# A change to a kernel

A Trainium2 kernel in raw Bass. Each change is traced through the code before it is run; then its result is given, and at the end why.

## The inputs

The reference program's inputs, by name, type and shape:

~~~text
x: float32 [8, 256, 128]
ctx_1024: float32 [8, 256, 128]
mask_BxS2_ik0: int32 [8, 256]
mask_BxSxS2_fk1: float32 [8, 256, 256]
L0_attn_Wq: float32 [128, 128]
L0_attn_Wk: float32 [128, 128]
L0_attn_Wv: float32 [128, 128]
L0_attn_Wo: float32 [128, 128]
L0_xattn_Wq: float32 [128, 128]
L0_xattn_bq: float32 [128]
L0_xattn_Wk: float32 [128, 128]
L0_xattn_bk: float32 [128]
L0_xattn_Wv: float32 [128, 128]
L0_xattn_bv: float32 [128]
L0_xattn_Wo: float32 [128, 128]
L0_xattn_bo: float32 [128]
L0_ffn_w_gate: float32 [512, 128]
L0_ffn_w_up: float32 [512, 128]
L0_ffn_w_down: float32 [128, 512]
L1_attn_norm_w: float32 [4, 128]
L1_attn_norm_b: float32 [4, 128]
L1_attn_in_proj_w: float32 [4, 128, 512]
L1_attn_conv_w: float32 [4, 256, 4]
L1_attn_conv_b: float32 [4, 256]
L1_attn_xproj_w: float32 [4, 256, 96]
L1_attn_dtproj_w: float32 [4, 64, 256]
L1_attn_dtproj_b: float32 [4, 256]
L1_attn_A_log: float32 [4, 256, 16]
L1_attn_skip_D: float32 [4, 256]
L1_attn_out_proj_w: float32 [4, 256, 128]
L1_attn_fn_w: float32 [128]
L1_attn_fn_b: float32 [128]
L1_xattn_w_q: float32 [16, 128, 64]
L1_xattn_w_k: float32 [16, 128, 64]
L1_xattn_w_v: float32 [16, 128, 64]
L1_xattn_w_o: float32 [16, 64, 128]
L1_ffn_router_w: float32 [8, 128]
L1_ffn_router_b: float32 [8]
L1_ffn_expert_w: float32 [8, 128, 128]
L1_ffn_expert_b: float32 [8, 128]
~~~

## The kernel

This version passes the check below. Parts that the changes do not touch are left out, as marked.

~~~python
from contextlib import ExitStack
import concourse.bass as bass
from concourse import mybir
ALU = mybir.AluOpType
ACT = mybir.ActivationFunctionType
AX = mybir.AxisListType
F32 = mybir.dt.float32
BF16 = mybir.dt.bfloat16
I32 = mybir.dt.int32
ds = bass.ds
P = 128
B = 8
L = 256
T = B * L
NT = T // P
CH = 512
HALF = 1024
NH = 16
# ... lines 19 to 26 left out
NE = 8
class Chip:
# ... lines 29 to 32 left out
        self.made = []
    def sb(self, name, shape, dt=F32):
        return self.ctx.enter_context(self.nc.sbuf_tensor(name, shape, dt))
    def psb(self, bank):
        return self.ps[:, bank, :].bitcast(BF16)
class Stage:
    def __init__(self, chip, name):
        self.nc, self.name, self.ctx = chip.nc, name, ExitStack()
        self.whole, self.made = chip.whole, chip.made
# ... lines 42 to 46 left out
    def sb(self, name, shape, dt=F32):
        return self.ctx.enter_context(self.nc.sbuf_tensor(f"{self.name}_{name}", shape, dt))
    def sem(self, name):
        made = self.whole.enter_context(self.nc.semaphore(f"{self.name}_{name}"))
        self.made.append(made)
        return made
def constants(c):
# ... lines 54 to 61 left out
    with Stage(c, "const") as s:
        made = s.sem("made")
        with nc.Block() as block:
            @block.gpsimd
            def _(pool):
# ... lines 67 to 73 left out
                pool.affine_select(out=c.ident[:, :], in_=c.ident[:, :], compare_op=ALU.not_equal, fill=1.0,
                                   base=0, pattern=[[-1, P]], channel_multiplier=1).then_inc(made, 1)
                pool.affine_select(out=c.centre[:, :], in_=c.centre[:, :], compare_op=ALU.not_equal,
                                   fill=1.0 - 1.0 / P, base=0, pattern=[[-1, P]],
                                   channel_multiplier=1).then_inc(made, 1)
# ... lines 79 to 81 left out
def load_stage(c, g):
    nc = c.nc
    with Stage(c, "load") as s:
# ... lines 85 to 112 left out
        banks = [jobs[i:i + 4] for i in range(0, len(jobs), 4)]
        with nc.Block() as block:
# ... lines 115 to 121 left out
            def _(act):
# ... lines 123 to 129 left out
                for n in range(1, 8, 2):
                    act.wait_ge(turned, n + 1)
                    dst = c.cT if n < 4 else c.xT
                    act.activation(dst[:, (n % 4) * CH:(n % 4 + 1) * CH], c.ps[:, n % 4, :], ACT.Copy).then_inc(copied_act, 1)
# ... lines 134 to 139 left out
                for h in range(4):
                    act.wait_ge(lnv_done, h + 1)
                    act.activation(rstd[:, h * CH:(h + 1) * CH], lnv[:, h * CH:(h + 1) * CH], ACT.Exp,
                                   scale=-0.5).then_inc(rstd_done, 1)
# ... lines 144 to 188 left out
            def _(dve):
                for n in range(0, 8, 2):
                    dve.wait_ge(turned, n + 1)
                    dst = c.cT if n < 4 else c.xT
                    dve.tensor_copy(dst[:, (n % 4) * CH:(n % 4 + 1) * CH], c.ps[:, n % 4, :]).then_inc(copied_dve, 1)
                dve.wait_ge(mask_read, 16)
                dve.tensor_scalar(c.maskrow[:, :, :], mi[:, :, :], 0.0, MASKED, ALU.is_equal, ALU.mult).then_inc(mask_done, 1)
                dve.wait_ge(mask_done, 1)
                dve.tensor_reduce(c.present[:, :], c.maskrow[:, :, :], AX.X, ALU.max).then_inc(mask_done, 1)
# ... lines 198 to 200 left out
                dve.reciprocal(absent[:, :], c.present[:, :]).then_inc(mask_done, 1)
                dve.wait_ge(mask_done, 4)
                dve.tensor_tensor(c.present[:, :], c.present[:, :], absent[:, :], ALU.mult).then_inc(mask_done, 1)
                dve.wait_ge(weights_in, 16 * 13)
                for k, src in enumerate((wg[:, 0:4, :], wg[:, 4:8, :], wd[:, :])):
                    dve.tensor_reduce(part[:, k:k + 1], src, AX.XY if k < 2 else AX.X, ALU.add,
                                      apply_absolute_value=True).then_inc(sums, 1)
                for h in range(4):
                    dve.wait_ge(rstd_done, h + 1)
                    dve.tensor_tensor(c.xn[:, h * CH:(h + 1) * CH], c.ps[:, 4 + h, :], rstd[:, h * CH:(h + 1) * CH],
                                      ALU.mult).then_inc(normed, 1)
                for n in (8, 9):
                    a = n - 8
                    dve.wait_ge(turned, n + 1)
                    dve.tensor_copy(c.wqk[:, 2 * a:2 * a + 2, :], c.ps[:, n % 4, 0:2 * P]
                                    .rearrange("p (a d) -> p a d", a=2)).then_inc(step, 1)
                    dve.tensor_copy(c.wvo[:, 2 * a:2 * a + 2, :], c.ps[:, n % 4, 2 * P:4 * P]
# ... lines 218 to 225 left out
                dve.tensor_scalar(c.wmean[:, :], c.ps[:, 4, 0:3], 1.0 / (F * P), 1e-5, ALU.mult, ALU.max).then_inc(step, 1)
                dve.wait_ge(step, 3)
                dve.reciprocal(wscale[:, :], c.wmean[:, :]).then_inc(step, 1)
                dve.wait_ge(step, 4)
                for k, src in enumerate((wg[:, 0:4, :], wg[:, 4:8, :], wd[:, :])):
# ... lines 231 to 233 left out
                    dve.tensor_scalar(w, src, wscale[:, k:k + 1], ROUND, ALU.mult, ALU.add).then_inc(step, 1)
# ... lines 235 to 237 left out
                for k, dst in enumerate((wgq[:, 0:4, :], wgq[:, 4:8, :], wdq[:, :])):
# ... lines 239 to 241 left out
                    dve.tensor_scalar(dst, w, -1.0, None, ALU.max).then_inc(ternary, 1)
# ... lines 243 to 246 left out
                dve.tensor_scalar(c.bqk[:, 0:1], c.bqk[:, 0:1], 8.0 ** -0.5, None, ALU.mult).then_inc(qcopied, 1)
class Norm:
    def __init__(self, c, sq, lnv, rstd):
        self.c, self.sq, self.lnv, self.rstd = c, sq, lnv, rstd
        self.base = 4 * c.norms
        c.norms += 1
    def on_tensor(self, pe):
        c, base = self.c, self.base
        centred, squared, var_done, _, _, _, done = c.norm_sems
        for h in range(4):
            pe.matmul(c.ps[:, h, :], c.centre[:, :], c.xT[:, h * CH:(h + 1) * CH], start=True, stop=True).then_inc(centred, 1)
        for h in range(4):
            pe.wait_ge(squared, base + h + 1)
            pe.matmul(c.ps[:, 4 + h, :], c.average[:, :], self.sq[:, h * CH:(h + 1) * CH],
                      start=True, stop=True).then_inc(var_done, 1)
        pe.wait_ge(done, base + 4)
    def on_scalar(self, act):
        c, base = self.c, self.base
        centred, squared, var_done, lnv_done, rstd_done, _, _ = c.norm_sems
        for h in range(4):
            act.wait_ge(centred, base + h + 1)
            act.activation(self.sq[:, h * CH:(h + 1) * CH], c.ps[:, h, :], ACT.Square).then_inc(squared, 1)
        for h in range(4):
            act.wait_ge(var_done, base + h + 1)
            act.activation(self.lnv[:, h * CH:(h + 1) * CH], c.ps[:, 4 + h, :], ACT.Ln, bias=c.eps[:, 0:1]).then_inc(lnv_done, 1)
        for h in range(4):
            act.wait_ge(lnv_done, base + h + 1)
            act.activation(self.rstd[:, h * CH:(h + 1) * CH], self.lnv[:, h * CH:(h + 1) * CH], ACT.Exp,
                           scale=-0.5).then_inc(rstd_done, 1)
    def on_vector(self, dve):
        c, base = self.c, self.base
        _, _, _, _, rstd_done, _, done = c.norm_sems
        for h in range(4):
            dve.wait_ge(rstd_done, base + h + 1)
            dve.tensor_tensor(c.xn[:, h * CH:(h + 1) * CH], c.ps[:, h, :], self.rstd[:, h * CH:(h + 1) * CH],
                              ALU.mult).then_inc(done, 1)
        dve.wait_ge(done, base + 4)
def norm_stage(c, name, src, dst, gain=None, bias=None, add_to=None, prefetch=None, cleared=()):
    nc = c.nc
    with Stage(c, name) as s:
# ... lines 287 to 289 left out
        centred, squared, var_done, lnv_done, rstd_done, scaled, done = c.norm_sems
        base = 4 * c.norms
        c.norms += 1
        with nc.Block() as block:
            if prefetch:
                @block.sync
                def _(sp):
                    prefetch(sp)
                @block.gpsimd
                def _(pool):
                    for made in cleared:
                        pool.sem_clear(made)
            @block.tensor
            def _(pe):
                for h in range(4):
                    pe.matmul(c.ps[:, h, :], c.centre[:, :], src[:, h * CH:(h + 1) * CH],
                              start=True, stop=True).then_inc(centred, 1)
                for h in range(4):
                    pe.wait_ge(squared, base + h + 1)
                    pe.matmul(c.ps[:, 4 + h, :], c.average[:, :], sq[:, h * CH:(h + 1) * CH],
                              start=True, stop=True).then_inc(var_done, 1)
            @block.scalar
            def _(act):
                for h in range(4):
                    act.wait_ge(centred, base + h + 1)
                    act.activation(sq[:, h * CH:(h + 1) * CH], c.ps[:, h, :], ACT.Square).then_inc(squared, 1)
                for h in range(4):
                    act.wait_ge(var_done, base + h + 1)
                    act.activation(lnv[:, h * CH:(h + 1) * CH], c.ps[:, 4 + h, :], ACT.Ln,
                                   bias=c.eps[:, 0:1]).then_inc(lnv_done, 1)
                for h in range(4):
                    act.wait_ge(lnv_done, base + h + 1)
                    act.activation(rstd[:, h * CH:(h + 1) * CH], lnv[:, h * CH:(h + 1) * CH], ACT.Exp,
                                   scale=-0.5).then_inc(rstd_done, 1)
            @block.vector
            def _(dve):
                for h in range(4):
                    cols = slice(h * CH, (h + 1) * CH)
                    dve.wait_ge(rstd_done, base + h + 1)
                    if add_to is None and gain is None:
                        dve.tensor_tensor(dst[:, cols], c.ps[:, h, :], rstd[:, cols], ALU.mult).then_inc(done, 1)
                        continue
                    dve.tensor_tensor(sq[:, cols], c.ps[:, h, :], rstd[:, cols], ALU.mult).then_inc(scaled, 1)
                    dve.wait_ge(scaled, 2 * h + 1)
                    dve.tensor_scalar(lnv[:, cols], sq[:, cols], gain, bias, ALU.mult, ALU.add).then_inc(scaled, 1)
                    dve.wait_ge(scaled, 2 * h + 2)
                    dve.tensor_tensor(add_to[:, cols], add_to[:, cols], lnv[:, cols], ALU.add).then_inc(done, 1)
# ... lines 337 to 541 stand in the diff
    small = not masked_rows
    W = NH * D
    OG = W // P
    QB = max(1, OG // 2)
    NQK = 2 * QB
    NV = max(1, 2 * W // CH)
    NP = NQK + NV
    GRP = 4 if small else 2
    NG = NH // GRP
    NO = 1 if small else 4
    RP, RT = 8, 8
    LAG = 4
    FIRST_UNIT = NH // 2
    SCALE = float(D) ** -0.5
    O0 = 4
    WO = 5 if small else 7
    wq, wk, wv, wo = weights
    m = None if small else c.mask1
    def head(n):
        return 4 * (n % 4) + n // 4 if small else n
    with Stage(c, name) as s:
        cb = s.sb("cb", [P, L])
        q = s.sb("q", [P, 2, OG, L])
        mx = s.sb("mx", [P, 2, 2])
        den = s.sb("den", [P, RP, 2])
        rec = s.sb("rec", [P, RP, 2])
        pr = s.sb("pr", [P, RP, 2, L])
        pT = s.sb("pT", [P, RT, 2, L])
        oT = s.sb("oT", [P, OG, L])
        sm = s.sb("sm", [P, 2, 2, L])
        if masked_rows:
            k = s.sb("k", [P, 2, NH, L])
            v = s.sb("v", [P, 2, 2, W])
            neg = s.sb("neg", [P, 2, L])
        else:
            k = s.sb("k", [P, 2, L])
            v = s.sb("v", [P, 2, 2, 4, 160])
            mr = s.sb("mr", [P, 2, L])
            km = s.sb("km", [P, 2, NH, L])
            mine = s.sb("mine", [P, NH])
        (consts, ctx_in, proj, evac, neg_done, km_done, scores, s_free, shifted, max_done,
         exp_done, rec_done, pr_done, turned, pT_done, pv, oT_done, out_done, x_done) = (s.sem(n) for n in (
            "consts ctx_in proj evac neg_done km_done scores s_free shifted max_done exp_done "
            "rec_done pr_done turned pT_done pv oT_done out_done x_done").split())
        flat = pr[:, :, :, :].rearrange("p a t k -> p (a t k)")
        norm = Norm(c, flat[:, 0:T], flat[:, T:2 * T], pT[:, 0:RT // 2, :, :].rearrange("p a t q -> p (a t q)"))
        def looped(eng, body):
            body(0, 0, True, True, False)
            body(1, 1, True, False, False)
            with eng.Fori(1, B // 2 - 1) as i:
                body(i * 2, 0, False, False, False)
                body(i * 2 + 1, 1, False, False, False)
            body(B - 2, 0, False, False, False)
            body(B - 1, 1, False, False, True)
# ... lines 596 to 602 left out
        def groups(n, b, p, first):
            done = n - LAG
            if done <= 0:
                if first or done % GRP or done + NH <= 0:
                    return []
                return [((done + NH) // GRP - 1, b - 1, 1 - p, False)]
            return [(done // GRP - 1, b, p, first)] if done % GRP == 0 and done <= NH else []
        with nc.Block() as block:
            @block.gpsimd
            def _(pool):
                if small:
                    pool.memset(v[:, :, :, :], 0.0).then_inc(consts, 1)
                    pool.memset(mine[:, :], 1.0).then_inc(consts, 1)
                    pool.wait_ge(consts, 2)
                    pool.affine_select(out=mine[:, :], in_=mine[:, :], compare_op=ALU.is_ge, fill=0.0, base=0,
                                       pattern=[[-D, NH]], channel_multiplier=1).then_inc(consts, 1)
                    pool.wait_ge(consts, 3)
                    pool.affine_select(out=mine[:, :], in_=mine[:, :], compare_op=ALU.is_ge, fill=0.0, base=D - 1,
                                       pattern=[[D, NH]], channel_multiplier=-1).then_inc(consts, 1)
                else:
                    pool.memset(k[:, :, :], 0.0).then_inc(consts, 1)
                def body(b, p, fresh, first, last):
                    for n in range(NH):
                        pool.wait_ge(rec_done, b * NH + n + 1)
                        r = n % RP
                        pool.tensor_tensor(pr[:, r, :, :], pr[:, r, :, :],
                                           rec[:, r, :].unsqueeze(2).broadcast_to([P, 2, L]), ALU.mult).then_inc(pr_done, 1)
                looped(pool, body)
            @block.tensor
            def _(pe):
# ... lines 633 to 635 left out
                def project(b, n, first, second):
                    bank = c.ps[:, 6 + n % 2, :]
                    if n >= 2:
                        pe.wait_ge(evac, b * NP + n - 1)
                    elif not first:
                        pe.wait_ge(evac, b * NP)
                    if 6 + n == WO and not first and not second:
                        pe.wait_ge(x_done, b - 1)
                    if n < NQK:
                        w, src = (wq, c.xn) if n < QB else (wk, c.cT)
                        for j in range(min(2, OG)):
                            gr = 2 * (n % QB) + j
                            mm = pe.matmul(bank[:, j * L:(j + 1) * L], w[:, gr * P:(gr + 1) * P],
                                           src[:, ds(b * L, L)], start=True, stop=True)
                    else:
                        if n == NQK:
                            pe.wait_ge(ctx_in, b + 1)
                        if small:
                            for t in range(2):
                                mm = pe.matmul(bank[:, t * P:(t + 1) * P], cb[:, t * P:(t + 1) * P], wv,
                                               start=True, stop=True)
                        else:
                            t, half = divmod(n - NQK, 2)
                            mm = pe.matmul(bank, cb[:, t * P:(t + 1) * P], wv[:, half * CH:(half + 1) * CH],
                                           start=True, stop=True)
                    mm.then_inc(proj, 1)
                def score(b, p, n, first):
                    bank = c.ps[:, n % 2, :]
                    if n == 0:
                        pe.wait_ge(evac, b * NP + NQK)
                    if n >= 2 or not first:
                        pe.wait_ge(max_done if small else s_free, b * NH + n - 1)
                    h = head(n)
                    if small:
                        pe.wait_ge(km_done, b * NH + n + 1)
                    for t in range(2):
                        if small:
                            mm = pe.matmul(bank[:, t * L:(t + 1) * L], q[:, p, 0, t * P:(t + 1) * P], km[:, p, h, :],
                                           start=True, stop=True)
                        else:
                            mm = pe.matmul(bank[:, t * L:(t + 1) * L], q[:, p, h // 2, t * P:(t + 1) * P],
                                           k[:, p, h, :], start=True, stop=True)
                    mm.then_inc(scores, 1)
                def turn(b, n, first):
# ... lines 680 to 682 left out
                    for kt in range(2):
                        for t in range(2):
                            mm = pe.transpose(c.ps[:, 2 + n % 2, kt * L + t * P:kt * L + (t + 1) * P],
                                              pr[:, n % RP, t, kt * P:(kt + 1) * P], c.ident[:, :])
                    mm.then_inc(turned, 1)
                def weigh(b, p, g, first):
                    if g == 0:
                        pe.wait_ge(evac, b * NP + NP)
                        if small and not first:
                            pe.wait_ge(oT_done, b)
                    if not small and g % 2 == 0 and (g >= 4 or not first):
                        pe.wait_ge(oT_done, b * NO + g // 2 - 1)
                    pe.wait_ge(pT_done, b * NH + (g + 1) * GRP)
                    for kt in range(2):
                        for n in range(g * GRP, (g + 1) * GRP):
                            h = head(n)
                            if small:
                                i, a = h // 4, h % 4
                                mm = pe.matmul(c.ps[32 * i:32 * i + 32, O0, 0:L], v[:, p, kt, i, 32 * a:32 * a + 32],
                                               pT[:, n % RT, kt, :], start=(g == 0 and kt == 0),
                                               stop=(g == NG - 1 and kt == 1), skip_group_check=True)
                            else:
                                r = h % 2
                                at = (h // 2 % 2) * L
                                mm = pe.matmul(c.ps[64 * r:64 * r + 64, O0 + h // 4 % 2, at:at + L],
                                               v[:, p, kt, h * D:(h + 1) * D], pT[:, n % RT, kt, :],
                                               start=(kt == 0), stop=(kt == 1))
                    mm.then_inc(pv, 1)
                def out_projection(b, fresh, last):
                    pe.wait_ge(oT_done, b * NO)
                    if not fresh:
                        pe.wait_ge(x_done, b - 1)
                    if not small and not last:
                        pe.wait_ge(evac, b * NP + NP)
                    for gr in range(OG):
                        mm = pe.matmul(c.ps[:, WO, 0:L], wo[:, gr * P:(gr + 1) * P], oT[:, gr, :],
                                       start=(gr == 0), stop=(gr == OG - 1))
                    mm.then_inc(out_done, 1)
# ... lines 721 to 727 left out
                def body(b, p, fresh, first, last):
                    for n in range(NH):
                        score(b, p, n, first)
                        if not last:
                            for a in units(n):
                                project(b + 1, a, False, first)
                        if n == LAG + 3 and not first:
                            out_projection(b, fresh, False)
                        step(b, p, n, first)
# ... lines 737 to 740 left out
            def evacuate_turned(eng, b, n, first):
                eng.wait_ge(turned, b * NH + n + 1)
                if n >= RT or not first:
                    eng.wait_ge(pv, b * NG + (n - RT) // GRP + 1)
                src = c.ps[:, 2 + n % 2, :]
                dst = pT[:, n % RT, :, :].rearrange("p t q -> p (t q)")
                if small:
                    eng.tensor_copy(dst, src).then_inc(pT_done, 1)
# ... lines 749 to 751 left out
            def _(act):
                norm.on_scalar(act)
                def evacuate(b, p, n, first, second):
                    act.wait_ge(proj, b * NP + n + 1)
                    bank = c.ps[:, 6 + n % 2, :]
                    if n < NQK:
                        scale = SCALE if n < QB else 1.0
# ... lines 759 to 765 left out
                        else:
# ... lines 767 to 770 left out
                            for r in range(2) if n >= QB else ():
                                row = slice(64 * r, 64 * r + 64)
# ... lines 773 to 798 left out
                def body(b, p, fresh, first, last):
                    for n in range(NH):
                        if not last:
                            for a in units(n):
                                evacuate(b + 1, 1 - p, a, False, first)
                        if small and n + 4 < NH:
                            keys_of_head(b, p, n + 4)
                        elif small and not last:
                            if n + 4 == NH:
                                act.wait_ge(evac, b * NP + NP + NQK)
                            keys_of_head(b + 1, 1 - p, n + 4 - NH)
                        step(b, p, n, first)
                        if n >= RP or not first:
                            act.wait_ge(turned, b * NH + n - RP + 1)
                        act.wait_ge(max_done, b * NH + n + 1)
                        for t in range(2):
                            a = act.activation(pr[:, n % RP, t, :], sm[:, n % 2, t, :], ACT.Exp,
                                               bias=mx[:, n % 2, t:t + 1], scale=-1.0,
                                               accum_out=den[:, n % RP, t:t + 1])
                        a.then_inc(exp_done, 1)
                        if n == 4 and not last:
                            act.wait_ge(proj, b * NP + NP)
                            act.activation(cb[:, :], c.cT[:, ds(b * L + L, L)], ACT.Copy).then_inc(ctx_in, 1)
# ... lines 822 to 825 left out
            def _(dve):
                norm.on_vector(dve)
                def maximum(b, p, n, first):
                    dve.wait_ge(scores, b * NH + n + 1)
                    bank = c.ps[:, n % 2, :].rearrange("p (t k) -> p t k", t=2)
# ... lines 831 to 841 left out
                def invert(b, n, first):
                    dve.wait_ge(exp_done, b * NH + n + 1)
                    if n >= RP or not first:
                        dve.wait_ge(pr_done, b * NH + n - RP + 1)
                    dve.reciprocal(rec[:, n % RP, :], den[:, n % RP, :]).then_inc(rec_done, 1)
# ... lines 847 to 875 left out
                def body(b, p, fresh, first, last):
                    if masked_rows:
                        if not first:
                            dve.wait_ge(max_done, b * NH)
                        dve.tensor_scalar(neg[:, :, :], m[:, ds(b * 2, 2), :], 1.0, 1.0e8,
                                          ALU.subtract, ALU.mult).then_inc(neg_done, 1)
                        dve.wait_ge(neg_done, b + 1)
                    for n in range(NH):
                        maximum(b, p, n, first)
                        step(b, p, n, first)
                        if n == LAG + 4 and not first:
                            finish(b)
# ... lines 888 to 891 left out
def ffn_stage(c):
# ... lines 893 to 895 left out
    with Stage(c, "ffn") as s:
# ... lines 897 to 918 left out
        def looped(eng, step):
            for t in range(FIRST):
                step(t, t % 2, t)
            with eng.Fori(FIRST // 2, LAST // 2) as i:
                for p in range(2):
                    step(i * 2 + p, p, FIRST)
            for t in range(LAST, LAST + 3):
                step(t, t % 2, t)
# ... lines 927 to 1049 left out
def mamba_stage(c, g):
    nc = c.nc
    XB = RANK + 2 * NS
    QUARTERS = 4
# ... lines 1054 to 1070 left out
    with Stage(c, "ma") as s:
# ... lines 1072 to 1079 left out
        A = s.sb("A", [P, 2, 2, GQ, NO])
# ... lines 1081 to 1132 left out
        with nc.Block() as block:
# ... lines 1134 to 1190 left out
            def _(pool):
# ... lines 1192 to 1197 left out
                pool.affine_select(out=fold[:, :], in_=fold[:, :], compare_op=ALU.is_ge, fill=0.0,
                                   base=0, pattern=[[-NI, E32]], channel_multiplier=1).then_inc(consts, 1)
                pool.wait_ge(consts, 4)
                pool.affine_select(out=fold[:, :], in_=fold[:, :], compare_op=ALU.is_ge, fill=0.0,
                                   base=NI - 1, pattern=[[NI, E32]], channel_multiplier=-1).then_inc(consts, 1)
# ... lines 1203 to 1256 left out
            def _(pe):
# ... lines 1258 to 1297 left out
                def out_projection(f):
                    b = (f // QUARTERS) % 2
                    pe.wait_ge(gated, 2 * f + 2)
                    for h in range(2):
                        mm = pe.matmul(c.ps[:, PA, :], w_out[:, b, h, :], z[:, f % 3, h, :], start=(h == 0), stop=(h == 1))
                    mm.then_inc(out_ps, 1)
# ... lines 1304 to 1357 left out
            def _(act):
                def decay(k):
# ... lines 1360 to 1369 left out
                    for a in range(2):
                        no = 2 * np_ + a
                        e = act.activation(c.ps[:, 2 * (k % 2) + a, :], dtR[:, unit(f, h), q, :], ACT.Exp,
                                           scale=A[:, (f // QUARTERS) % 2, h, q, no:no + 1])
# ... lines 1374 to 1515 left out
def expert_stage(c):
    nc = c.nc
    xn = c.xn
    with Stage(c, "moe") as s:
# ... lines 1520 to 1523 left out
        before = s.sb("before", [P, NE, NE])
# ... lines 1525 to 1532 left out
        consts, logits, step, exp_done, picked, turned, pT_done, spread, masked, used, acc = (s.sem(x) for x in (
            "consts", "logits", "step", "exp_done", "picked", "turned", "pT_done", "spread", "masked", "used", "acc"))
        out_done, routed, biased = s.sem("out_done"), s.sem("routed"), s.sem("biased")
        part_1, left, part_2, part_3 = s.sem("part_1"), s.sem("left"), s.sem("part_2"), s.sem("part_3")
        NI = 2 * NE
# ... lines 1538 to 1540 left out
        with nc.Block() as block:
            @block.gpsimd
            def _(pool):
# ... lines 1544 to 1546 left out
                pool.affine_select(out=before[:, :, :], in_=before[:, :, :], compare_op=ALU.is_gt, fill=0.0, base=0,
                                   pattern=[[1, NE], [-1, NE]], channel_multiplier=0).then_inc(consts, 1)
# ... lines 1549 to 1677 left out
def decoder_kernel(nc, g):
    with ExitStack() as ctx:
        c = Chip(nc, ctx)
        c.ps = ctx.enter_context(nc.psum_tensor("ps", [P, 8, CH], F32))
        c.xT = c.sb("xT", [P, T])
        c.cT = c.sb("cT", [P, T])
        c.xn = c.sb("xn", [P, T])
        c.norm_sems = [ctx.enter_context(nc.semaphore(f"norm_{n}")) for n in ("centred", "squared", "var_done", "lnv_done", "rstd_done",
# ... lines 1686 to 1698 left out
            c.wvo = c.sb("wvo", [P, 4, P])
            c.wqk = c.sb("wqk", [P, 4, P])
# ... lines 1701 to 1718 left out
        W = NH * 64
# ... lines 1720 to 1761 left out
~~~

## The check

Each version is built for the chip and then run in the instruction-level simulator with its race detector on. The run must end, and the outputs must be finite and agree with the reference within bounds. A version can fail by a data race, a semaphore race, a deadlock, NaN or inf, wrong values, a read of memory that it has not written, or a refusal by the build. The simulator fills memory that was never written with NaN and refuses most reads of bytes that still belong to an earlier tile.

## Change 1, to the kernel above

~~~diff
--- before.py
+++ after.py
@@ -337,205 +337,243 @@
 def linear_attention_stage(c):
     nc = c.nc
     D = P // NH
-    RS = 8
+    RS = 16
     GRP = 4
     NG = NH // GRP
-    def head(n):
-        return 4 * (n % 4) + n // 4
+    NPAIR = NH // 2
     with Stage(c, "la") as s:
-        xb = s.sb("xb", [P, 2, L])
         low = s.sb("low", [P, 2 * L])
         qk = s.sb("qk", [P, 2, 2, L])
-        qm = s.sb("qm", [P, 2, NH, L])
+        qm = s.sb("qm", [P, 2, 4, L])
         cum = s.sb("cum", [P, L])
         qc = s.sb("qc", [P, L])
         rec = s.sb("rec", [P, 2, L])
         v = s.sb("v", [P, 2, 2, 4, 160])
-        sc = s.sb("sc", [P, RS, 3 * P])
-        tri = s.sb("tri", [P, 3, P])
+        sc = s.sb("sc", [P, RS, 3, P])
+        tri = s.sb("tri", [P, P])
         ones = s.sb("ones", [P, L])
-        mine = s.sb("mine", [P, NH])
+        mine = s.sb("mine", [P, 4, 4])
+        member = s.sb("member", [P, 4])
         group = s.sb("group", [P, NH, D])
         on = s.sb("on", [P, L])
-        (made, x_in, proj, v_proj, low_done, exp_done, feat, cum_done, qc_done, den_done, rec_done, v_done, qm_done,
-         scores, sc_done, pv, scaled, on_done, out_done, x_done) = (s.sem(n) for n in (
-            "made x_in proj v_proj low_done exp_done feat cum_done qc_done den_done rec_done v_done qm_done "
-            "scores sc_done pv scaled on_done out_done x_done").split())
-        def looped(eng, body):
-            body(0, 0, True, True, False)
-            body(1, 1, True, False, False)
-            with eng.Fori(1, B // 2 - 1) as i:
-                body(i * 2, 0, False, False, False)
-                body(i * 2 + 1, 1, False, False, False)
-            body(B - 2, 0, False, False, False)
-            body(B - 1, 1, False, False, True)
+        (made, proj, v_proj, low_done, exp_done, feat, cum_done, qc_done, den_done, rec_done, v_done, qm_done,
+         scores, sc_dve, sc_act, pv, scaled, on_done, out_done, x_done, member_done) = (s.sem(n) for n in (
+            "made proj v_proj low_done exp_done feat cum_done qc_done den_done rec_done v_done qm_done "
+            "scores sc_dve sc_act pv scaled on_done out_done x_done member_done").split())
+        PV, W = 6, 7
+        def tokens(b):
+            return slice(b * L, (b + 1) * L)
+        def banks(j):
+            return slice(2 * (j % 3), 2 * (j % 3) + 2)
+        def slots(j):
+            return slice(2 * (j % NPAIR), 2 * (j % NPAIR) + 2)
         with nc.Block() as block:
             @block.gpsimd
             def _(pool):
-                pool.memset(tri[:, :, :], 1.0).then_inc(made, 1)
+                pool.memset(tri[:, :], 1.0).then_inc(made, 1)
                 pool.memset(v[:, :, :, :, :], 0.0).then_inc(made, 1)
-                pool.memset(mine[:, :], 1.0).then_inc(made, 1)
+                pool.memset(mine[:, :, :], 1.0).then_inc(made, 1)
                 pool.memset(group[:, :, :], 1.0).then_inc(made, 1)
                 pool.memset(ones[:, :], 1.0).then_inc(made, 1)
                 pool.wait_ge(made, 5)
-                for k in (0, 2):
-                    pool.affine_select(out=tri[:, k, :], in_=tri[:, k, :], compare_op=ALU.is_ge, fill=0.0,
-                                       base=0, pattern=[[1, P]], channel_multiplier=-1).then_inc(made, 1)
-                for dst, rest in ((mine[:, :], []), (group[:, :, :], [[0, D]])):
+                pool.affine_select(out=tri[:, :], in_=tri[:, :], compare_op=ALU.is_ge, fill=0.0,
+                                   base=0, pattern=[[1, P]], channel_multiplier=-1).then_inc(made, 1)
+                for dst, pattern in ((mine[:, :, :], [[-D, 4], [-4 * D, 4]]), (group[:, :, :], [[-D, NH], [0, D]])):
                     pool.affine_select(out=dst, in_=dst, compare_op=ALU.is_ge, fill=0.0, base=0,
-                                       pattern=[[-D, NH]] + rest, channel_multiplier=1).then_inc(made, 1)
-                pool.wait_ge(made, 9)
-                for dst, rest in ((mine[:, :], []), (group[:, :, :], [[0, D]])):
+                                       pattern=pattern, channel_multiplier=1).then_inc(made, 1)
+                pool.wait_ge(made, 8)
+                for dst, pattern in ((mine[:, :, :], [[D, 4], [4 * D, 4]]), (group[:, :, :], [[D, NH], [0, D]])):
                     pool.affine_select(out=dst, in_=dst, compare_op=ALU.is_ge, fill=0.0, base=D - 1,
-                                       pattern=[[D, NH]] + rest, channel_multiplier=-1).then_inc(made, 1)
+                                       pattern=pattern, channel_multiplier=-1).then_inc(made, 1)
+                def weighted_q(b):
+                    pool.wait_ge(cum_done, b + 1)
+                    if b >= 1:
+                        pool.wait_ge(den_done, b)
+                    pool.tensor_tensor(qc[:, :], qk[:, b % 2, 0, :], cum[:, :], ALU.mult).then_inc(qc_done, 1)
+                def add_eps(b):
+                    pool.wait_ge(scaled, b + 1)
+                    pool.tensor_scalar(on[:, :], on[:, :], 1e-12, None, ALU.add).then_inc(on_done, 1)
+                weighted_q(0)
+                for b in range(B):
+                    if b >= 1:
+                        add_eps(b - 1)
+                    if b + 1 < B:
+                        weighted_q(b + 1)
+                add_eps(B - 1)
             @block.tensor
             def _(pe):
-                def project(b, p, first):
-                    pe.wait_ge(x_in, b + 1)
-                    if not first:
-                        pe.wait_ge(feat, b)
+                def project(b):
+                    if b >= 1:
                         pe.wait_ge(v_done, b)
+                        pe.wait_ge(rec_done, b)
+                    if b >= 3:
+                        pe.wait_ge(x_done, b - 2)
                     for k in range(2):
-                        mm = pe.matmul(c.ps[:, 6, k * L:(k + 1) * L], c.wqk[:, k, :], xb[:, p, :], start=True, stop=True)
+                        mm = pe.matmul(c.ps[:, W, k * L:(k + 1) * L], c.wqk[:, k, :], c.xn[:, tokens(b)], start=True, stop=True)
                     mm.then_inc(proj, 1)
+                def project_values(b):
+                    pe.wait_ge(feat, b + 1)
                     for t in range(2):
-                        mm = pe.matmul(c.ps[:, 7, t * P:(t + 1) * P], xb[:, p, t * P:(t + 1) * P], c.wvo[:, 0, :],
+                        mm = pe.matmul(c.ps[:, W, t * P:(t + 1) * P], c.xn[:, b * L + t * P:b * L + (t + 1) * P], c.wvo[:, 0, :],
                                        start=True, stop=True)
                     mm.then_inc(v_proj, 1)
-                def denominator(b, first):
+                def denominator(b):
                     pe.wait_ge(qc_done, b + 1)
-                    if not first:
-                        pe.wait_ge(rec_done, b)
-                    pe.matmul(c.ps[:, 4, 0:L], group[:, :, :].rearrange("p h d -> p (h d)"), qc[:, :],
+                    pe.wait_ge(v_done, b + 1)
+                    pe.matmul(c.ps[:, W, L:2 * L], group[:, :, :].rearrange("p h d -> p (h d)"), qc[:, :],
                               start=True, stop=True).then_inc(den_done, 1)
-                def score(b, p, n, first):
-                    h = head(n)
-                    bank = c.ps[:, n % 2, :]
-                    pe.wait_ge(qm_done, b * NH + n + 1)
-                    if n >= 2 or not first:
-                        pe.wait_ge(sc_done, b * NH + n - 1)
-                    pe.matmul(bank[:, 0:L], qk[:, p, 1, 0:P], qm[:, p, h, :], start=True, stop=True)
-                    pe.matmul(bank[:, L:L + P], qk[:, p, 1, P:L], qm[:, p, h, P:L],
-                              start=True, stop=True).then_inc(scores, 1)
-                def weigh(b, p, g, fresh):
+                def score(b, m):
+                    j = b * NPAIR + m
+                    a, p = m // 2, b % 2
+                    pe.wait_ge(qm_done, 4 * b + a + 1)
+                    if j >= 3:
+                        pe.wait_ge(sc_act, j - 2)
+                    for kt in range(2):
+                        for r in range(2):
+                            i = 2 * (m % 2) + r
+                            row = slice(32 * i, 32 * i + 32)
+                            mm = pe.matmul(c.ps[:, 2 * (j % 3) + r, 2 * kt * P:2 * P + kt * P],
+                                           qk[row, p, 1, kt * P:(kt + 1) * P], qm[row, p, a, kt * P:L], start=True, stop=True)
+                    mm.then_inc(scores, 1)
+                def weigh(b, g):
+                    p = b % 2
                     if g == 0:
                         pe.wait_ge(v_done, b + 1)
-                        if not fresh:
-                            pe.wait_ge(scaled, b - 1)
-                    pe.wait_ge(sc_done, b * NH + (g + 1) * GRP)
+                        if b >= 1:
+                            pe.wait_ge(scaled, b)
+                    pe.wait_ge(sc_dve, b * NPAIR + 2 * g + 2)
+                    pe.wait_ge(sc_act, b * NPAIR + 2 * g + 2)
                     for kt in range(2):
-                        for n in range(g * GRP, (g + 1) * GRP):
-                            h = head(n)
-                            i, a = h // 4, h % 4
-                            mm = pe.matmul(c.ps[32 * i:32 * i + 32, 2 + p, kt * P:L], v[:, p, kt, i, 32 * a:32 * a + 32],
-                                           sc[:, n % RS, 0:L] if kt == 0 else sc[:, n % RS, L:L + P],
+                        for i in range(4):
+                            n = g * GRP + i
+                            mm = pe.matmul(c.ps[32 * i:32 * i + 32, PV, kt * P:L],
+                                           v[:, p, kt, i, 32 * g:32 * g + 32],
+                                           sc[:, n % RS, 0:2, :].rearrange("p a q -> p (a q)") if kt == 0 else sc[:, n % RS, 2, :],
                                            start=(g == 0 and kt == 0), stop=(g == NG - 1 and kt == 1),
                                            skip_group_check=True)
                     mm.then_inc(pv, 1)
-                def out_projection(b, fresh):
-                    pe.wait_ge(on_done, b)
-                    if not fresh:
-                        pe.wait_ge(x_done, b - 1)
-                    pe.matmul(c.ps[:, 5, 0:L], c.wvo[:, 1, :], on[:, :], start=True, stop=True).then_inc(out_done, 1)
-                pe.wait_ge(made, 11)
-                project(0, 0, True)
-                denominator(0, True)
-                def body(b, p, fresh, first, last):
-                    for n in range(NH):
-                        score(b, p, n, first)
-                        if n == 1 and not first:
-                            weigh(b - 1, 1 - p, NG - 1, True)
-                        if n == 3 and not last:
-                            project(b + 1, 1 - p, False)
-                        if n == 6 and not first:
-                            out_projection(b, fresh)
-                        if n > GRP and n % GRP == 1:
-                            weigh(b, p, n // GRP - 1, fresh)
-                        if n == 12 and not last:
-                            denominator(b + 1, False)
-                looped(pe, body)
-                weigh(B - 1, 1, NG - 1, True)
-                out_projection(B, False)
+                def out_projection(b):
+                    pe.wait_ge(on_done, b + 1)
+                    pe.wait_ge(v_done, min(b + 3, B))
+                    pe.wait_ge(rec_done, min(b + 3, B))
+                    if b >= 1:
+                        pe.wait_ge(x_done, b)
+                    pe.matmul(c.ps[:, W, 0:L], c.wvo[:, 1, :], on[:, :], start=True, stop=True).then_inc(out_done, 1)
+                pe.wait_ge(made, 10)
+                project(0)
+                project_values(0)
+                denominator(0)
+                for b in range(B):
+                    for m in range(NPAIR):
+                        score(b, m)
+                        if m == 0 and b >= 1:
+                            weigh(b - 1, NG - 1)
+                        if m == 1 and b + 1 < B:
+                            project(b + 1)
+                        if m == 3 and b + 1 < B:
+                            project_values(b + 1)
+                        if m in (3, 5, 7):
+                            weigh(b, m // 2 - 1)
+                        if m == 4 and b + 1 < B:
+                            denominator(b + 1)
+                        if m == 6 and b >= 1:
+                            out_projection(b - 1)
+                weigh(B - 1, NG - 1)
+                out_projection(B - 1)
             @block.scalar
             def _(act):
-                def copy_x(b, p, fresh):
-                    if not fresh:
-                        act.wait_ge(v_proj, b - 1)
-                    act.activation(xb[:, p, :], c.xn[:, ds(b * L, L)], ACT.Copy).then_inc(x_in, 1)
-                def prepare(b, p, fresh):
+                def exponentials(b):
                     act.wait_ge(proj, b + 1)
-                    act.activation(low[:, :], c.ps[:, 6, :], ACT.Relu, scale=-1.0).then_inc(low_done, 1)
+                    if b >= 1:
+                        act.wait_ge(feat, b)
+                    act.activation(low[:, :], c.ps[:, W, :], ACT.Relu, scale=-1.0).then_inc(low_done, 1)
                     act.wait_ge(low_done, b + 1)
                     act.activation(low[:, :], low[:, :], ACT.Exp, scale=-1.0).then_inc(exp_done, 1)
+                def values(b):
                     act.wait_ge(v_proj, b + 1)
-                    if not fresh:
-                        act.wait_ge(pv, b * NG - NG)
-                    act.activation(v[:, p, :, :, :].rearrange("p t i (a c) -> p (t i) a c", c=40)[:, :, :, 0:D],
-                                   c.ps[:, 7, 0:L].rearrange("p (i a d) -> p i a d", a=4, d=D), ACT.Copy).then_inc(v_done, 1)
+                    if b >= 2:
+                        act.wait_ge(pv, (b - 1) * NG)
+                    act.activation(v[:, b % 2, :, :, :].rearrange("p t i (a c) -> p (t i) a c", c=40)[:, :, :, 0:D],
+                                   c.ps[:, W, 0:L].rearrange("p (i a d) -> p i a d", a=4, d=D), ACT.Copy).then_inc(v_done, 1)
+                def own_rows(b, a):
                     act.wait_ge(feat, b + 1)
-                    if not fresh:
-                        act.wait_ge(scores, b * NH - NH)
-                    for n in range(NH):
-                        h = head(n)
-                        act.activation(qm[:, p, h, :], qk[:, p, 0, :], ACT.Copy, scale=mine[:, h:h + 1]).then_inc(qm_done, 1)
-                act.wait_ge(made, 11)
-                copy_x(0, 0, True)
-                copy_x(1, 1, True)
-                prepare(0, 0, True)
-                prepare(1, 1, True)
-                copy_x(2, 0, False)
-                prepare(2, 0, False)
-                copy_x(3, 1, False)
-                with act.Fori(1, B // 2 - 1) as i:
-                    for p in range(2):
-                        prepare(i * 2 + p + 1, 1 - p, False)
-                        copy_x(i * 2 + p + 2, p, False)
-                prepare(B - 1, 1, False)
+                    if b >= 2:
+                        act.wait_ge(scores, (b - 1) * NPAIR)
+                    act.activation(qm[:, b % 2, a, :], qk[:, b % 2, 0, :], ACT.Copy, scale=member[:, a:a + 1]).then_inc(qm_done, 1)
+                def keep_full(b, m):
+                    j = b * NPAIR + m
+                    act.wait_ge(sc_dve, j + 1)
+                    if j >= NPAIR:
+                        act.wait_ge(pv, (j - NPAIR) // 2 + 1)
+                    act.activation(sc[:, slots(j), 1, :], c.ps[:, banks(j), P:2 * P], ACT.Copy).then_inc(sc_act, 1)
+                exponentials(0)
+                act.wait_ge(member_done, 1)
+                act.wait_ge(made, 10)
+                for a in range(4):
+                    own_rows(0, a)
+                values(0)
+                for b in range(B):
+                    for m in range(NPAIR):
+                        keep_full(b, m)
+                        if b + 1 < B:
+                            if m == 1:
+                                exponentials(b + 1)
+                            if m >= 4:
+                                own_rows(b + 1, m - 4)
+                            if m == 4:
+                                values(b + 1)
             @block.vector
             def _(dve):
-                def features(b, p):
+                def features(b):
+                    p = b % 2
                     dve.wait_ge(exp_done, b + 1)
-                    dve.scalar_tensor_tensor(out=qk[:, p, :, :].rearrange("p a l -> p (a l)"), in0=c.ps[:, 6, :],
+                    if b >= 2:
+                        dve.wait_ge(scores, (b - 1) * NPAIR)
+                        dve.wait_ge(qc_done, b - 1)
+                        dve.wait_ge(qm_done, 4 * (b - 1))
+                    dve.scalar_tensor_tensor(out=qk[:, p, :, :].rearrange("p a l -> p (a l)"), in0=c.ps[:, W, :],
                                              scalar=0.0, in1=low[:, :], op0=ALU.max, op1=ALU.add).then_inc(feat, 1)
                     dve.wait_ge(feat, b + 1)
+                    if b >= 1:
+                        dve.wait_ge(qc_done, b)
                     dve.tensor_tensor_scan(cum[:, :], ones[:, :], qk[:, p, 1, :], 0.0, ALU.mult, ALU.add).then_inc(cum_done, 1)
-                    dve.wait_ge(cum_done, b + 1)
-                    dve.tensor_tensor(qc[:, :], qk[:, p, 0, :], cum[:, :], ALU.mult).then_inc(qc_done, 1)
-                def invert(b, p):
+                def invert(b):
                     dve.wait_ge(den_done, b + 1)
-                    dve.reciprocal(rec[:, p, :], c.ps[:, 4, 0:L]).then_inc(rec_done, 1)
-                def keep_causal(b, n, first):
-                    dve.wait_ge(scores, b * NH + n + 1)
-                    if n >= RS or not first:
-                        dve.wait_ge(pv, b * NG + (n - RS) // GRP + 1)
-                    dve.tensor_tensor(sc[:, n % RS, :], c.ps[:, n % 2, 0:3 * P], tri[:, :, :].rearrange("p a q -> p (a q)"),
-                                      ALU.mult).then_inc(sc_done, 1)
-                def divide(b, p):
+                    dve.reciprocal(rec[:, b % 2, :], c.ps[:, W, L:2 * L]).then_inc(rec_done, 1)
+                def keep_causal(b, m):
+                    j = b * NPAIR + m
+                    dve.wait_ge(scores, j + 1)
+                    if j >= NPAIR:
+                        dve.wait_ge(pv, (j - NPAIR) // 2 + 1)
+                    dve.tensor_tensor(sc[:, slots(j), 0:3:2, :],
+                                      c.ps[:, banks(j), 0:3 * P].rearrange("p r (a q) -> p r a q", a=3)[:, :, 0:3:2, :],
+                                      tri[:, :].unsqueeze(1).unsqueeze(1).broadcast_to([P, 2, 2, P]), ALU.mult).then_inc(sc_dve, 1)
+                def divide(b):
+                    p = b % 2
                     dve.wait_ge(pv, b * NG + NG)
                     dve.wait_ge(rec_done, b + 1)
-                    dve.tensor_tensor(on[:, :], c.ps[:, 2 + p, 0:L], rec[:, p, :], ALU.mult).then_inc(scaled, 1)
-                    dve.wait_ge(scaled, b + 1)
-                    dve.tensor_scalar(on[:, :], on[:, :], 1e-12, None, ALU.add).then_inc(on_done, 1)
+                    if b >= 1:
+                        dve.wait_ge(out_done, b)
+                    dve.tensor_tensor(on[:, :], c.ps[:, PV, 0:L], rec[:, p, :], ALU.mult).then_inc(scaled, 1)
                 def finish(b):
                     dve.wait_ge(out_done, b + 1)
-                    dve.tensor_tensor(c.xT[:, ds(b * L, L)], c.xT[:, ds(b * L, L)], c.ps[:, 5, 0:L],
-                                      ALU.add).then_inc(x_done, 1)
-                dve.wait_ge(made, 11)
-                features(0, 0)
-                invert(0, 0)
-                def body(b, p, fresh, first, last):
-                    for n in range(NH):
-                        keep_causal(b, n, first)
-                        if n == 2 and not first:
-                            divide(b - 1, 1 - p)
-                        if n == 7 and not first:
+                    dve.tensor_tensor(c.xT[:, tokens(b)], c.xT[:, tokens(b)], c.ps[:, W, 0:L], ALU.add).then_inc(x_done, 1)
+                dve.wait_ge(made, 10)
+                dve.tensor_reduce(member[:, :], mine[:, :, :], AX.X, ALU.add).then_inc(member_done, 1)
+                features(0)
+                invert(0)
+                for b in range(B):
+                    for m in range(NPAIR):
+                        keep_causal(b, m)
+                        if m == 2 and b >= 1:
+                            divide(b - 1)
+                        if m == 2 and b + 1 < B:
+                            features(b + 1)
+                        if m == 5 and b + 1 < B:
+                            invert(b + 1)
+                        if m == 7 and b >= 1:
                             finish(b - 1)
-                        if n == 8 and not last:
-                            features(b + 1, 1 - p)
-                        if n == 13 and not last:
-                            invert(b + 1, 1 - p)
-                looped(dve, body)
-                divide(B - 1, 1)
+                divide(B - 1)
                 finish(B - 1)
 def cross_attention_stage(c, name, D, masked_rows, weights):
     nc = c.nc
~~~

### Trace

1. Hunks in order.
 - Constants: `RS` goes 8→16, `head` is dropped and `NPAIR` = 8.
 - Buffers: `xb` is gone, `qm` becomes [P,2,4,L], `sc` [P,16,3,P], `tri` [P,P], `mine` [P,4,4], and `member` [P,4] is new.
 - Semaphores: `x_in` and `sc_done` go; `sc_dve`, `sc_act` and `member_done` come.
 - PSUM: scores use banks 0–5 in three pairs, `PV` is bank 6, and `W` is bank 7 for all projections.
 - Pool: new `made` counts, plus `weighted_q` and `add_eps`.
 - Tensor: row-sliced `score`, one PV bank, everything else in W.
 - Scalar: `exponentials`, `values`, `own_rows`, `keep_full`.
 - Vector: `keep_causal` writes two of three blocks, a `member` reduce is added, and waits move. The dynamic loop is unrolled.

2. Constants on Pool. Five memsets give 5; `tri` and the two first selects give 8, met by `wait_ge(made, 8)`; two more give 10. PE, ACT and DVE wait for 10. The `mine` pattern keeps 0 ≤ p−8x−32y ≤ 7, so x is a and y is i, head 4i+a. Reducing X sums y, so `member[p,a]` is 1 when (p//8)%4 = a. ACT has `wait_ge(member_done, 1)` before `own_rows`. All counts agree.

3. Score values. For m=3: a=1, i=2,3, rows 64–95 and 96–127. The product over 32 rows with member a leaves exactly head 4i+a. Slots are 2m+r = 6,7 = 4a+i. `weigh` g=1 reads n=4+i with `v[..., i, 32:64]`, which holds head a=1 at column 40, thus output row 32i+8+d. The old `head(n)` = 4(n%4)+n//4 gives the same map. Columns: kt=0 writes 0:256, kt=1 writes 256:384 with q 128:256. `tri` keeps q ≥ p and goes on blocks 0 and 2; block 1 (keys 0–127, queries 128–255) is copied whole. That is causal and complete.

4. Are the row tiles legal? K=32 operands start at 0/32/64/96 in both operands, which the Trainium skill's TensorE page allows. The PSUM page's warning is that different row tiles may not write one PSUM bank together. Within a pair, r=0 and r=1 go to `2 * (j % 3) + r`, two banks; kt=1 repeats the same row tile in the same bank. The next pair uses another bank pair. Reuse at j+3 waits `sc_act` ≥ j−2 in new numbering, so pair j−3 has been read. One increment on the last matmul suffices because matmuls complete in order.

5. Score bank readers. DVE waits `scores` ≥ j+1; ACT waits `sc_dve` ≥ j+1, so the two never read the bank pair together. PE waiting on `sc_act` thereby covers DVE too. Example j=3: `sc_act` ≥ 1 means pair 0 is read by both. No bank conflict.

6. `sc` reuse. At j=8, slots 0,1, both writers wait `pv` ≥ 1, the first group's weigh; at j=15, `pv` ≥ 4. `weigh(b,g)` waits 8b+2g+2 on both semaphores, its two pairs. At g=3 that is 8b+8. Written blocks (0,2 by DVE; 1 by ACT) are disjoint and all three exist before reading.

7. Operand shapes. Output `sc[:, slots, 0:3:2, :]` is [P,2,2,P], source [P,2,2,P] with strides 512, 256, 1, and `tri` broadcast to [P,2,2,P]: three free dims each, matching the three 3-D patterns of the tensor-tensor form. Only one input is in PSUM. Reading two banks in one instruction is allowed. `keep_full` is [P,2,P] on both sides.

8. Bank W, the riskiest place. Its accesses in order for b+1:
 - `project(b+1)` waits `v_done` b+1, `rec_done` b+1 and `x_done` b−1. At b=2 that is 3, 3, 1; the last earlier `out_projection` was for batch 0 in body 1, and `finish(0)` gives `x_done` 1. At b=1 no out projection has been issued yet, since `m == 6` comes after `m == 1`.
 - ACT Relu then DVE `features` read; `features` follows `exp_done`, which follows `low_done`, so these reads are apart.
 - `project_values` waits `feat` b+2: both reads over.
 - `denominator` waits `v_done` b+2: the ACT read is over.
 - `out_projection(b-1)` waits `v_done` and `rec_done` b+2: `invert` is over. For the last it is `min(B+2,B)` = 8.
 - `finish` reads after `out_done`; the last `out_projection` waits `x_done` 7.
 Every change of owner has a wait.

9. PV bank. Is it overwritten before division? `weigh(b,0)` waits `scaled` ≥ b, which `divide(b-1)` posts after `pv` ≥ 4b. Start is set once per quadrant at g=0, kt=0 over all 256 columns, so later matmuls accumulate; quadrants are independent for `has_written`.

10. SBUF waits. `qk` slot for b is rewritten after `scores` 8(b−1), `qc_done` b−1 and `qm_done` 4(b−1): all three readers of b−2 on other engines. `cum` is rewritten after `qc_done` b; `low` after `feat` b; `qc` after `den_done` b; `qm` after `scores` 8(b−1); `v` after `pv` 4(b−1). `on` is rewritten after `out_done` b, and the Pool epsilon waits `scaled` b+1 before PE waits `on_done`. Could `rec` be rewritten early? `invert(b+1)` follows `den_done`, which follows `qc_done` b+2, which follows Pool's `add_eps(b-1)` and its `scaled` b wait; `divide(b-1)` is therefore complete.

11. Deadlock, middle trip b=2. PE score 0,1 need `qm_done` 9, posted by ACT in body 1. `weigh(1,3)` needs pairs 14,15, posted in body 1. `project(3)` needs DVE's `invert(2)` and `finish(0)`, both body 1. ACT m=1 then runs `exponentials(3)`; DVE m=2 runs `divide(1)` (`pv` 8 from `weigh(1,3)`, `out_done` 1 from body 1), then `features(3)`. PE's `project_values(3)` after score 3 follows. `denominator(3)` needs ACT's `values(3)`, placed after `keep_full` m=4, whose score 4 PE has already issued. Pool's `add_eps(1)` then `weighted_q(3)` match DVE's order. DVE `invert(3)` at m=5 needs score 5, issued after `denominator`. `out_projection(1)` at m=6 needs it; `finish(1)` at m=7 follows. No cycle. Start: `denominator(0)` waits `values(0)` after `own_rows(0,·)`, fed by `features(0)`. End: `weigh(7,3)`, `divide`, `add_eps(7)`, `out_projection(7)`, `finish(7)` form a chain.

12. Semaphores and space. Each semaphore has one incrementing engine, so no wait is met by mixed sources. The total count rises by one; the full tally of the kernel is in omitted lines. SBUF: `qm` falls 24 KiB, `sc` grows 12 KiB, `xb` leaves 2 KiB, so the sum shrinks. `c.xn` is now read directly; norm writes it before this stage, and nothing printed here writes it.

13. Weighing. No missing wait or wrong index was found. The riskiest access is PE's reuse of bank 7 for the out projection while another batch's values and denominator live there; `pe.wait_ge(rec_done, min(b + 3, B))` and the `v_done` line beside it close it. Residual doubt lies with builder acceptance of stepped slices and of row tile 96, which the printed lines do not settle. The forecast is a pass.

Verdict before the run: it passes the check (chance of passing: 82 in 100).

### Result

The version passed the check. It also gave the right result on a Trainium2 chip.

## Why change 1 passed

A near version failed with a data race:

~~~text
PsumBankConflict: PSUM bank conflict (core 0): PE WRITE(ps) and the earlier DVE READ(ps) both use PSUM bank 7, partitions 0-31, and nothing orders them: the earlier instruction is DVE instruction #60 and engine PE is only synchronized with DVE instructions through #58.
Prior Instruction I-1605 : DVE Reciprocal wait:S[la_den_done]>=3 out=[dt.float32@la_rec_set:[[512, 128], [1, 256]]] in=[dt.float32@ps_set+3840:[[4096, 128], [1, 256]]]  update:S[la_rec_done]++1
[cut]
~~~

From that version to this one:

~~~diff
--- before.py
+++ after.py
@@ -455,8 +455,7 @@
                 def out_projection(b):
                     pe.wait_ge(on_done, b + 1)
-                    if b + 1 < B:
-                        pe.wait_ge(v_done, b + 2)
-                        pe.wait_ge(rec_done, b + 2)
-                    else:
+                    pe.wait_ge(v_done, min(b + 3, B))
+                    pe.wait_ge(rec_done, min(b + 3, B))
+                    if b >= 1:
                         pe.wait_ge(x_done, b)
                     pe.matmul(c.ps[:, W, 0:L], c.wvo[:, 1, :], on[:, :], start=True, stop=True).then_inc(out_done, 1)
~~~

The weakest place is bank 7, `W`, which serves every projection.

In body b the PE issues `denominator(b + 1)` at `m == 4`, then `out_projection(b - 1)` at `m == 6`. DVE's `invert(b + 1)` reads `c.ps[:, W, L:2 * L]`, and the output projection writes `c.ps[:, W, 0:L]`: other columns, same bank. The PSUM page says two engines on one bank and quadrant collide even at disjoint columns; the message applies that to bank 7.

Inside the function b is one lower than the body's index. Two batches ahead, the inversion is complete only at `rec_done` b + 3, so `pe.wait_ge(rec_done, min(b + 3, B))` is the exact count, capped at 8. The `v_done` line matches it.

The near version waited b + 2. Its message shows a Reciprocal waiting `la_den_done` >= 3 and reading at element 3840, which is 7 × 512 + 256: `invert(2)`. The PE write is not named, but the versions differ only in `out_projection`, and the first PE write of bank 7 after `denominator(2)` is `out_projection(0)` in body 1, where the old count 2 covers only `invert(1)`, while the passing count is 3. The pass and the chip result are for the version with that wait; no chip run of the near version is shown.

The trace in hindsight. The decisive step is 8, with 13 naming the line: `out_projection(b-1)` waits `rec_done` b+2 in the body's numbering, which is the near version's missing count. Recounted: `project(3)` waits 3, 3 and 1; `made` reaches 10; the pair 15 wait is `pv` 4; semaphores go from 20 to 21; `qm` falls 24 KiB and `sc` grows 12 KiB.

Step 12 left the whole kernel's semaphore tally to omitted lines. The pass settles that tally for the build, and step 13's doubt about stepped slices and row tile 96; the right result on the chip supports the row tiles there too.

To carry over. When several projections are folded into one PSUM bank, list the bank's accesses in issue order and check that each PE write waits for the last other-engine read issued before it, counting batches ahead and ignoring column ranges.
